# A change to a kernel

A Trainium2 kernel in Tile. Each change is traced through the code before it is run; then its result is given, and at the end why.

## The kernel

This version passes the check below. Parts that the changes do not touch are left out, as marked.

~~~python
from contextlib import ExitStack
import numpy as np
import concourse.bacc as bacc
import concourse.bass as bass
import concourse.tile as tile
from concourse import mybir
from concourse.bass_utils import run_bass_kernel_spmd
from concourse.masks import make_identity
F32 = mybir.dt.float32
F16 = mybir.dt.float16
BF16 = mybir.dt.bfloat16
I32 = mybir.dt.int32
F8 = mybir.dt.float8e4
AF = mybir.ActivationFunctionType
OP = mybir.AluOpType
# ... lines 16 to 20 left out
R = 64
# ... lines 22 to 24 left out
CA = 18
# ... lines 26 to 38 left out
class Dims:
    def __init__(self, N, E):
# ... lines 41 to 45 left out
        self.NA = -(-self.T // CA)
        self.NCH = -(-self.T // CT)
        self.TP = max(self.NA * CA, self.NCH * CT)
# ... lines 49 to 54 left out
        self.NG = self.ND * SB * self.GPB
        self.NQ = -(-(self.NG + 1) // 128)
        assert N % W == 0
    def tiles(self, c, size=CT):
# ... lines 59 to 87 left out
def pack(inp, spec):
    cols = []
    for _, w, rows in spec:
# ... lines 91 to 93 left out
        cols.append(c)
# ... lines 95 to 99 left out
def host_layout(inp, N, E):
# ... lines 101 to 107 left out
    tlast = np.append(dst[127::128], dst[-1:])[: d.T]
# ... lines 109 to 114 left out
    a = dict(
# ... lines 116 to 123 left out
        tspan=np.stack([pad(t, 128 * nq, 0).reshape(128, nq) for t in (tfirst, tlast)], axis=1),
        slot=np.repeat(pad(tfirst, d.NA * CA, BIG).reshape(d.NA, CA), SPAN, axis=1).T,
# ... lines 126 to 128 left out
        origins=np.array(
            [W * d.seg(c, CA) for c in range(d.NA)] + [W * d.seg(c, CT) for c in range(d.NCH)],
# ... lines 131 to 145 left out
class Gnn:
    def __init__(self, tc, N, E, ap, out, ctx):
        self.tc, self.nc, self.d, self.ap, self.out = tc, tc.nc, Dims(N, E), ap, out
        self.cp = ctx.enter_context(tc.tile_pool(name="cp", bufs=1))
        self.dr = ctx.enter_context(tc.tile_pool(name="dr", bufs=1, space=DRAM))
    def setup(self):
# ... lines 152 to 182 left out
        nc.vector.tensor_scalar(self.center, self.II, 1.0 / D, None, op0=OP.subtract)
# ... lines 184 to 199 left out
        self.off = const("off", [1, d.NA + d.NCH], I32)
# ... lines 201 to 225 left out
    def places(self, pool):
        nc, d, ap = self.nc, self.d, self.ap
        n = d.NA + d.NCH
# ... lines 229 to 237 left out
        nc.vector.tensor_tensor(off, t["bases"], t["origins"], op=OP.subtract)
# ... lines 239 to 242 left out
        nc.vector.tensor_tensor(f, t["basesx"], t["bases"], op=OP.subtract)
# ... lines 244 to 251 left out
        nc.vector.tensor_tensor(g, sp[:, 1, :], sp[:, 0, :], op=OP.subtract)
        nc.vector.tensor_scalar(g, g, float(SPAN - 1), None, op0=OP.is_gt)
        nc.vector.tensor_reduce(self.badcol[:, 21:22], g, axis=AX.X, op=OP.max)
    def prep(self, pp, pool):
# ... lines 256 to 272 left out
        at = pool.tile([128, NQ], I32, name="at")
        below(top[:, None, :].to_broadcast([128, NQ, RW]), cnt)
        nc.vector.tensor_scalar(at, cnt, 1.0, 0.0, op0=OP.subtract, op1=OP.max)
        yield
        for lev, table in ((0, ap["dmid"]), (1, ap["drows"])):
# ... lines 278 to 285 left out
            if lev == 0:
                t = pool.tile([128, NQ], F32, name="ridx")
                nc.vector.tensor_scalar(t, cnt, 1.0, 0.0, op0=OP.subtract, op1=OP.max)
# ... lines 289 to 291 left out
        nc.vector.scalar_tensor_tensor(rp, at, float(RW), cnt, op0=OP.mult, op1=OP.add)
# ... lines 293 to 305 left out
        nc.vector.tensor_tensor(gs, rpn, rpT, op=OP.subtract)
# ... lines 307 to 381 left out
    def keys(self, pool):
# ... lines 383 to 385 left out
        def load(i):
            sl = slice(i * q, min(d.T, i * q + q))
            t = []
            for k in ("src_n", "dst_n", "dstx_n"):
                t.append(pool.tile([128, q], I32, name="k" + k)[:, : sl.stop - sl.start])
                nc.scalar.dma_start(t[-1], ap[k][:, sl])
            return (sl, *t)
        def use(i, sl, s, t, u):
            n = sl.stop - sl.start
            hi = pool.tile([128, q], I32, name="khi", bufs=1)[:, :n]
            nc.vector.tensor_scalar(hi, s, 1.0 / BK, -0.498, op0=OP.mult, op1=OP.add)
            kl = pool.tile([128, q, 2], F32, name="kkl")[:, :n, :]
            nc.vector.scalar_tensor_tensor(
                kl[:, :, 0], t, float(d.NB), hi, op0=OP.mult, op1=OP.add
            )
            nc.vector.scalar_tensor_tensor(
                kl[:, :, 1], hi, float(-BK), s, op0=OP.mult, op1=OP.add
# ... lines 403 to 411 left out
        kp = pool.tile([128, pw, 2], F32, name="kp", bufs=1)
        nc.vector.memset(kp, float(1 << 22))
        full = npad // pw
        nc.scalar.dma_start(
            self.KL[e0 : e0 + full * pw, :].rearrange("(p t) v -> p t v", t=pw), kp[:full]
        )
        rest = npad - full * pw
        if rest:
            nc.scalar.dma_start(
                self.KL[e0 + full * pw :, :].rearrange("(p t) v -> p t v", t=rest), kp[:1, :rest]
# ... lines 422 to 434 left out
        for i, (k, p, n, j, of) in enumerate(pieces):
# ... lines 436 to 476 left out
                )
        return pv
    def rel_weights(self, Wr, pool, pp):
        nc = self.nc
        bas = [self.load_basis(q, pool, 8) for q in range(8)]
        yield
        for q in range(8):
            pv = self.products(bas[q], pp.tile([128, 512], F32, name="cps"), R // 2)
            nc.scalar.activation(
                Wr[:, :, 8 * q : 8 * q + 8].rearrange("i r o -> i o r"), pv, AF.Copy
            )
            yield
    def layer0(self, rest):
        nc, tc, d, ap = self.nc, self.tc, self.d, self.ap
        tp = tc.tile_pool
        with ExitStack() as c0:
            pool = lambda name, bufs, **k: c0.enter_context(tp(name=name, bufs=bufs, **k))
            self.one = pool("l0", 1)
            self.bp = pool("l0b", 2)
            self.gp = pool("l0g", 4)
            self.two = pool("l0t", 2)
            self.oh = pool("l0o", 8)
            self.segp = pool("l0s", 2)
            self.ps_s = pool("l0ps", 3, space=PSUM)
            self.pc = pool("l0pc", 3, space=PSUM)
            self.pm = pool("l0pm", 1, space=PSUM)
            self.layer0_chunks(rest)
    def layer0_chunks(self, rest):
        nc, tc, d, ap = self.nc, self.tc, self.d, self.ap
        NA, HR, NPAIR = d.NA, R // 2, CA // 2
        QT = QB * CA
        OHW = SPAN * HR
        tiles = lambda c: d.tiles(c, CA) if 0 <= c < NA else 0
        batch, G, X, S, OH = {}, {}, {}, {}, {}
        def load(b):
            sl = slice(b * QT, min(d.TP, b * QT + QT))
            n = sl.stop - sl.start
            t = {}
            for k, src, bufs in (("idx", "src_t", 2), ("et", "et_t", 1), ("dt", "dst_t", 1)):
                t[k] = self.bp.tile([128, QT], I32, name=k, bufs=bufs)[:, :n]
                nc.sync.dma_start(t[k], ap[src][:, sl])
            t["tb"] = self.bp.tile([128, QT], I32, name="tb", bufs=1)[:, :n]
            nc.sync.dma_start(t["tb"], ap["tfirst"][0:1, sl].to_broadcast([128, n]))
            t["w"] = self.bp.tile([128, QT], F32, name="wq")[:, :n]
            nc.sync.dma_start(t["w"], ap["w_t"][:, sl])
            batch[b] = t
        def work(b):
            t = batch[b]
            n = t["w"].shape[1]
            t["key"] = self.bp.tile([128, QT], F32, name="key")[:, :n]
            nc.vector.tensor_tensor(t["key"], t["dt"], t["tb"], op=OP.subtract)
            t["nodes"] = self.bp.tile([128, QT, SPAN], F16, name="nodes")[:, :n, :]
            nc.vector.tensor_tensor(
                t["nodes"], t["key"].unsqueeze(2).to_broadcast([128, n, SPAN]),
                self.iota16[:, None, :SPAN].to_broadcast([128, n, SPAN]), op=OP.is_equal,
            )
            nc.vector.scalar_tensor_tensor(
                t["key"], t["et"], float(SPAN), t["key"], op0=OP.mult, op1=OP.add
            )
            nc.vector.tensor_scalar(t["w"], t["w"], self.wscale[:, 0:1], None, op0=OP.mult)
        def col(c, k):
            o = c % QB * CA
            return batch[c // QB][k][:, o : o + tiles(c)]
        def gather(c):
            G[c] = self.gp.tile([128, CA, D], F32, name="G")
            ix = col(c, "idx")
            for j in range(tiles(c)):
                nc.gpsimd.indirect_dma_start(
                    out=G[c][:, j, :], out_offset=None, in_=ap["x"],
                    in_offset=bass.IndirectOffsetOnAxis(ap=ix[:, j : j + 1], axis=0),
                )
        def weigh(c, u):
            a, b = 6 * u, min(6 * u + 6, tiles(c))
            if a >= b:
                return
            if u == 0:
                X[c] = self.two.tile([128, CA, 2 * D], F16, name="X")
            g, hi, lo = G[c][:, a:b, :], X[c][:, a:b, 0:D], X[c][:, a:b, D : 2 * D]
            for j in range(a, b):
                nc.scalar.activation(
# ... lines 557 to 563 stand in the diff
            for j in pair(c, p):
                o = OH[c, j] = self.oh.tile([128, 2 * OHW], F16, name="OH")
                nc.vector.tensor_scalar(
                    o, self.iota16[:, : 2 * OHW], col(c, "key")[:, j : j + 1], None,
                    op0=OP.is_equal,
                )
        def sums(c, p):
            js = pair(c, p)
            if not js:
                return
            if p == 0:
                S[c] = self.two.tile([128, HR, CA * SPAN], F32, name="S")
            ps = self.ps_s.tile([128, 2, OHW], F32, name="ps")
            for i, j in enumerate(js):
                o = OH.pop((c, j))
                for part in range(2):
                    for h in range(2):
                        nc.tensor.matmul(
                            ps[D * h : D * h + D, i, :], X[c][:, j, D * part : D * part + D],
                            o[:, OHW * h : OHW * h + OHW], start=(part == 0), stop=(part == 1),
                        )
            n, a = len(js), 2 * SPAN * p
            nc.scalar.activation(
                S[c][:, :, a : a + n * SPAN].rearrange("i r (j k) -> i j r k", k=SPAN),
                ps[:, :n, :].rearrange("i j (r k) -> i j r k", k=SPAN), AF.Copy,
            )
        pp = self.pm.tile([128, D + 1 + 128], F32, name="pp")
        ph, pa, hs, sel = pp[:, 0 : D + 1], pp[: D + 1, D + 1 :], {}, {}
        def degrees(c):
            m = tiles(c) * SPAN
            if m:
                nc.tensor.matmul(
                    ph[:m, D:], col(c, "nodes").rearrange("p j k -> p (j k)"),
                    self.ones16, start=True, stop=True,
                )
        def multiply(c, i):
            m = tiles(c) * SPAN
            if not m:
                return
            for r in range(4 * i, 4 * i + 4):
                nc.tensor.matmul(
                    ph[:m, :D], S[c][:, r, :m], Wr[:, r, :], start=(r == 0), stop=(r == HR - 1)
                )
            if i == NPAIR - 2:
                del S[c]
                hs[c] = self.two.tile([CA * SPAN, D + 1], F32, name="hs")
                nc.scalar.activation(hs[c][:m], ph[:m, :], AF.Copy)
                sel[c] = self.two.tile([CA * SPAN, 128], F32, name="sel")
                nc.vector.tensor_scalar(
                    sel[c], self.iota[: CA * SPAN, :], slot[:, c : c + 1], None, op0=OP.is_equal
                )
        def place(c):
            m = tiles(c) * SPAN
            if m:
                nc.tensor.matmul(pa, hs.pop(c)[:m], sel.pop(c)[:m], start=True, stop=True)
        cur = [-1, None]
        def add(c):
            if not tiles(c):
                return
            while cur[0] < d.seg(c, CA):
                advance()
            off = nc.vector.value_load(
                self.off[0:1, c : c + 1], min_val=0, max_val=W + OVER - 128
            )
            a = cur[1][:, bass.ds(off, 128)]
            nc.vector.scalar_tensor_tensor(
                a, pa, self.unscale[: D + 1, :], a, op0=OP.mult, op1=OP.add
            )
        def advance():
            j, A = cur
            B = None
            if j + 1 < d.NS:
                B = self.segp.tile([D + 1, W + OVER], F32, name="A")
                if A is None:
                    nc.vector.memset(B, 0.0)
                else:
                    nc.vector.tensor_copy(B[:, 0:OVER], A[:, W:])
                    nc.vector.memset(B[:, OVER:], 0.0)
                xg[j + 1] = self.segment_load(j + 1, self.segp)
            if A is not None:
                nc.sync.dma_start(self.degd[0:1, W * j : W * j + W], A[D : D + 1, 0:W])
                todo.extend(
                    self.segment(j, A[:D, 0:W], xg.pop(j), self.segp, self.pm, A[D : D + 1, 0:W])
                )
            cur[0], cur[1] = j + 1, B
        xg, todo, late = {}, [], []
        count = None
        groups = list(range(d.NG))
        load(0)
        Wr = self.one.tile([128, HR, D], F32, name="Wr")
        slot = self.one.tile([CA * SPAN, NA], F32, name="slot")
        init, prep, counts = ExitStack(), ExitStack(), ExitStack()
        gather(0)
        ip = init.enter_context(tc.tile_pool(name="in", bufs=1))
        side = lambda name, bufs: prep.enter_context(
            tc.tile_pool(name=name, bufs=bufs, side="right")
        )
        prep_ = self.prep(self.pm, side("pr", 1))
        keys = self.keys(side("row", 2))
        weights = self.rel_weights(Wr, ip, self.pc)
        next(prep_)
        next(prep_)
        self.scales(ip, self.pm)
        work(0)
        gather(1)
        for u in range(2):
            weigh(0, u)
        while late:
            late.pop(0)[1]()
        onehots(0, 0)
        rest()
        def more():
            si = ip.tile([CA * SPAN, NA], I32, name="si")
            nc.scalar.dma_start(si, ap["slot"])
            bi = ip.tile([CA * SPAN, NA], I32, name="bi")
            nc.scalar.dma_start(bi, ap["bases"][0:1, :NA].to_broadcast([CA * SPAN, NA]))
            nc.vector.tensor_tensor(slot, si, bi, op=OP.subtract)
            nc.vector.tensor_scalar(slot, slot, self.kmod[: CA * SPAN, :], None, op0=OP.add)
            self.places(ip)
            init.close()
        for c in range(NA + 2):
            if (c + 4) % QB == 0 and (c + 4) * CA < d.T:
                load((c + 4) // QB)
            if (c + 3) % QB == 0 and (c + 3) * CA < d.T:
                work((c + 3) // QB)
            if tiles(c + 2):
                gather(c + 2)
            for i in range(NPAIR):
                if i < NPAIR - 1:
                    onehots(c, i + 1)
                else:
                    onehots(c + 1, 0)
                sums(c, i)
                if i:
                    multiply(c - 1, i - 1)
                else:
# ... lines 700 to 713 stand in the diff
                elif i in (4, 7):
                    weigh(c + 1, (i - 4) // 3)
                if todo and i % 3 == 2:
                    todo.pop(0)()
                if c == 0:
                    next(weights, None)
                if c == 0 and i == NPAIR - 1:
                    more()
                if i % 4 == 1 and prep_:
                    prep_ = None if next(prep_, 1) else prep_
                if keys and next(keys, 1):
                    keys = None
# ... lines 726 to 732 stand in the diff
            for f in todo:
                f()
            del todo[:]
        counts.close()
    def segment_load(self, j, pool):
        xg = pool.tile([D, W], F32, name="xg")
        self.nc.sync.dma_start(xg, self.ap["xT"][:, W * j : W * j + W])
        return xg
    def segment(self, j, A, xg, pool, pp, deg=None):
        nc, st = self.nc, {}
        def f0():
            st["h"] = pool.tile([D, W], F32, name="hr")
            nc.scalar.activation(st["h"], A, AF.Relu, bias=self.bias)
            st["ps"] = pp.tile([128, 512], F32, name="pt")
            nc.tensor.matmul(st["ps"][:D, :W], self.rw, xg, start=True, stop=True)
            for k in range(SB if deg is not None else 0):
                nc.tensor.matmul(
                    st["ps"][:BK, W + k : W + k + 1], deg[:, BK * k : BK * k + BK],
                    self.ones[D : D + 1, 0:1], start=True, stop=True,
                )
        def f1():
            st["r"] = pool.tile([D, W], F32, name="rr")
            nc.scalar.activation(st["r"], st["ps"][:D, :W], AF.Relu, bias=self.resb)
            if deg is not None:
                nc.scalar.activation(
                    self.deg[:, SB * j : SB * j + SB], st["ps"][:BK, W : W + SB], AF.Copy
                )
        def f2():
            h = st["h"]
            nc.vector.tensor_tensor(h, h, st["r"], op=OP.add)
            nc.vector.bn_stats(self.st[:, j, :], h)
            nc.sync.dma_start(self.yTd[:, W * j : W * j + W], h)
        return [f0, f1, f2]
    def norm(self, pool, y, out, n, tag=""):
        nc = self.nc
        s = pool.tile([BK, n], F32, name="lns" + tag)
        nc.vector.tensor_reduce(s, y, axis=AX.X, op=OP.add)
        nc.vector.tensor_scalar(s, s, 1.0 / D, None, op0=OP.mult)
        nc.vector.tensor_tensor(y, y, s.unsqueeze(2).to_broadcast([BK, n, D]), op=OP.subtract)
        q = pool.tile([BK, n, D], F32, name="lnq" + tag)
        nc.scalar.activation(q, y, AF.Square)
        v = pool.tile([BK, n], F32, name="lnv" + tag)
        nc.vector.tensor_reduce(v, q, axis=AX.X, op=OP.add)
        nc.vector.tensor_scalar(v, v, 1.0 / D, EPS, op0=OP.mult, op1=OP.add)
        nc.scalar.activation(v, v, AF.Sqrt)
        nc.vector.reciprocal(v, v)
        nc.vector.tensor_tensor(out, y, v.unsqueeze(2).to_broadcast([BK, n, D]), op=OP.mult)
    def split2(self, y, dst):
        nc = self.nc
        nc.scalar.activation(dst[:, :, 0:D], y, AF.Copy)
        nc.vector.tensor_tensor(dst[:, :, D : 2 * D], y, dst[:, :, 0:D], op=OP.subtract)
    def finish0(self, pool, wp, pp, pst, table=None, after=iter(())):
        nc, d, ap = self.nc, self.d, self.ap
        x1 = self.x1
        up, lo = slice(D, 128), slice(0, D)
        mv = pool.tile([D, 2], F32, name="mv0")
        nc.vector.bn_aggr(mv, self.st)
        rs = pool.tile([D, 2], F32, name="rs0")
        r, sh = rs[:, 0:1], rs[:, 1:2]
        nc.vector.tensor_scalar(r, mv[:, 1:2], EPS, None, op0=OP.add)
        nc.scalar.activation(r, r, AF.Sqrt)
        nc.vector.reciprocal(r, r)
        nc.vector.tensor_tensor(r, r, self.gamma[:D], op=OP.mult)
        nc.vector.tensor_tensor(sh, mv[:, 0:1], r, op=OP.mult)
        nc.vector.tensor_tensor(sh, self.beta[:D], sh, op=OP.subtract)
        ps = pst.tile([128, 512], F32, name="pt")[:, :2]
        nc.tensor.matmul(ps, self.I2, rs, start=True, stop=True)
        rs = pool.tile([128, 2], F32, name="rs1")
        nc.vector.tensor_copy(rs, ps)
        dg = pool.tile([128, D], F32, name="dg2")
        nc.vector.tensor_copy(dg[up], self.center[up])
        nc.vector.tensor_scalar(dg[lo], self.center[lo], rs[lo, 0:1], None, op0=OP.mult)
        if table is None:
            self.make_dinv(pool, pst)
        dx = pool.tile([BK, d.NB], F32, name="dx")
        nc.vector.tensor_scalar(dx, self.dinv, XS if table is None else 1.0, None, op0=OP.mult)
        for p0 in range(0, d.NS, 2):
            p1 = min(d.NS, p0 + 2)
            n, sl, m = SB * (p1 - p0), slice(SB * p0, SB * p1), slice(W * p0, W * p1)
            yx = wp.tile([128, 2 * W], F32, name="yx")[:, : W * (p1 - p0)]
            nc.sync.dma_start(yx[lo], self.yTd[:, m])
# ... lines 814 to 844 left out
    def spread(self, src2, src2d, first, epilogue, todo, seen=None):
        nc, d = self.nc, self.d
        NB, HB = d.NB, d.NB // 4
        held = []
        def run():
            todo.pop(0)[1]()
        tail = self.uncounted(src2, src2d, epilogue, todo, held)
        ntail = d.T - d.CD * CA
        pace = min(1 / 4.6, ntail / max(1, d.ND * NB - first - 20))
        done = 0
        for s in range(d.ND):
            ps = self.pm.tile([128, 512], F32, name="mps")
            for quarter in range(4):
# ... lines 858 to 869 left out
                for h in range(HB):
                    hi = quarter * HB + h
                    if hi % (14 if s else 7) == 6 and todo:
                        run()
                    while s == 0 and any(j == hi // SB for j, _ in todo):
                        run()
                    nc.tensor.matmul(
                        ps[:, :W].rearrange("p (s d) -> p s d", d=BK), src2[:, hi, :],
                        C[:, :, h, :], start=(hi == 0), stop=(hi == NB - 1),
                    )
                    while done < (NB * s + hi - first) * pace:
# ... lines 881 to 893 left out
    def uncounted(self, src2, src2d, epilogue, todo, held):
        nc, d = self.nc, self.d
        cur = [d.ND - 2, None]
        G = {}
        def gather(c):
            n = d.tiles(c, CA) if c < d.NA else 0
# ... lines 900 to 907 left out
        def advance():
# ... lines 909 to 920 left out
            if A is not None:
                if j == d.ND - 1:
                    held.append(A[:, 0:W])
                else:
                    todo.append((j, lambda: own(j, A)))
# ... lines 926 to 936 left out
        for c in range(d.CD, d.NA):
# ... lines 938 to 960 left out
    def edges1(self, pool):
        nc, d, ap = self.nc, self.d, self.ap
        nc_ = d.NA - d.CD
        sl = slice(d.CD * CA, d.NA * CA)
# ... lines 965 to 969 left out
        nc.sync.dma_start(b, ap["bases"][0:1, d.CD : d.NA].to_broadcast([128, nc_]))
        v = self.tdl.rearrange("p (c j) -> p c j", j=CA)
        nc.vector.tensor_tensor(
            v, v.bitcast(I32), b.unsqueeze(2).to_broadcast([128, nc_, CA]), op=OP.subtract
# ... lines 974 to 1088 left out
    def layer2(self):
        nc, tc, d = self.nc, self.tc, self.d
        with ExitStack() as c1:
            pool = lambda name, bufs, **k: c1.enter_context(tc.tile_pool(name=name, bufs=bufs, **k))
# ... lines 1093 to 1099 left out
    def layer2_chunks(self):
# ... lines 1101 to 1103 left out
        def advance():
# ... lines 1105 to 1114 left out
            if A is not None:
                todo.extend(self.segment2(j, A[:, 0:W], ready.pop(j), self.segp, self.p2))
            cur[0], cur[1] = j + 1, B
        for c in range(d.NCH):
# ... lines 1119 to 1123 left out
            for u0 in range(0, n, UT):
# ... lines 1125 to 1127 left out
                G = self.gp.tile([128, UT, H], F32, name="G2")
# ... lines 1129 to 1134 left out
                at = self.two.tile([DE, UT * 128], F32, name="at")
# ... lines 1136 to 1162 left out
                def scatter(G=G, S=S, m=m, u0=u0, n=n, pacc=pacc, c=c):
# ... lines 1164 to 1168 left out
                    if u0 + m == n:
                        while cur[0] < d.seg(c, CT):
                            advance()
                        off = nc.vector.value_load(
                            self.off[0:1, d.NA + c : d.NA + c + 1],
# ... lines 1174 to 1177 left out
                pend.append(scatter)
                if len(pend) > 1:
                    pend.pop(0)()
                if todo:
                    todo.pop(0)()
# ... lines 1183 to 1207 left out
    def segment2(self, j, A, ready, pool, pp):
# ... lines 1209 to 1227 left out
        def f1():
# ... lines 1229 to 1231 left out
            nc.vector.tensor_tensor(y, y, wide(m), op=OP.subtract)
# ... lines 1233 to 1256 left out
    def slow_sum(self, width, messages, gp, sp, pq):
# ... lines 1258 to 1265 left out
        with tc.For_i(0, d.NCH, 1) as c:
# ... lines 1267 to 1269 left out
            nc.vector.tensor_tensor(
                di, dc.unsqueeze(2).to_broadcast([128, CT, 128]),
                self.iota[:, None, :128].to_broadcast([128, CT, 128]), op=OP.subtract,
# ... lines 1273 to 1291 left out
    def general(self):
        nc, tc, d, ap = self.nc, self.tc, self.d, self.ap
        NB, tp = d.NB, tc.tile_pool
# ... lines 1295 to 1301 left out
        def messages0(c, dc, gp):
            s, e, w = chunk("src_t", c, gp), chunk("et_t", c, gp), chunk("w_t", c, gp, F32)
            nc.vector.scalar_tensor_tensor(s, s, float(R), e, op0=OP.mult, op1=OP.add)
            G = gp.tile([128, CT, D + 1], F32, name="sG")
# ... lines 1306 to 1311 left out
        def messages1(table):
            def f(c, dc, gp):
                s = chunk("src_t", c, gp)
                G = gp.tile([128, CT, D], F32, name="sG")
# ... lines 1316 to 1318 left out
        def messages2(c, dc, gp):
# ... lines 1320 to 1326 left out
            G = gp.tile([128, CT, H], F32, name="sG2")
# ... lines 1328 to 1339 left out
        def summed(width, messages):
            with ExitStack() as c1:
                gp = c1.enter_context(tp(name="sg", bufs=1))
                sp = c1.enter_context(tp(name="ss", bufs=2))
                pq = c1.enter_context(tp(name="sq", bufs=2, space=PSUM))
                self.pre_ps = c1.enter_context(tp(name="sq2", bufs=2, space=PSUM))
                self.slow_sum(width, messages, gp, sp, pq)
        with ExitStack() as c1:
            zp = c1.enter_context(tp(name="sz", bufs=2))
            one = c1.enter_context(tp(name="sz1", bufs=1))
            pp = c1.enter_context(tp(name="szp", bufs=3, space=PSUM))
            self.rel_table(zt, one, zp, pp)
        nk = -(-d.N // 128)
        with ExitStack() as c0:
            aggp = c0.enter_context(tp(name="saggp", bufs=1))
# ... lines 1355 to 1358 left out
            with ExitStack() as c1:
                pool = c1.enter_context(tp(name="sd", bufs=1))
                zp = c1.enter_context(tp(name="sdz", bufs=2))
                pp = c1.enter_context(tp(name="sdp", bufs=2, space=PSUM))
# ... lines 1363 to 1367 left out
            with ExitStack() as c1:
                pool = c1.enter_context(tp(name="sf0", bufs=1))
                wp = c1.enter_context(tp(name="sf0w", bufs=1))
                pp = c1.enter_context(tp(name="sf0p", bufs=4, space=PSUM))
                pst = c1.enter_context(tp(name="sf0s", bufs=1, space=PSUM))
                self.finish0(pool, wp, pp, pst, table=Xd)
            for table, stages in ((Xd, 1), (Md, 2)):
                summed(D, messages1(table))
                with ExitStack() as c1:
                    ep = c1.enter_context(tp(name="sep", bufs=2))
                    pe = c1.enter_context(tp(name="spe", bufs=2, space=PSUM))
# ... lines 1379 to 1413 left out
            with ExitStack() as c1:
                pool = c1.enter_context(tp(name="sf2", bufs=2))
                pp = c1.enter_context(tp(name="sf2b", bufs=2, space=PSUM))
# ... lines 1417 to 1420 left out
    def rel_table(self, zt, one, zp, pp):
# ... lines 1422 to 1424 left out
        lo, up = slice(0, D), slice(D, 2 * D)
        for q in range(8):
# ... lines 1427 to 1432 left out
            nc.scalar.activation(to(M1, lo), pv[lo], AF.Copy)
            nc.scalar.activation(to(M3, up), pv[up], AF.Copy)
            r = zp.tile([2 * D, 8, R], F32, name="wr")
            nc.vector.tensor_tensor(r, pv, w1, op=OP.subtract)
# ... lines 1437 to 1439 left out
            nc.vector.tensor_tensor(to(M3, lo), r[lo], w2[lo], op=OP.subtract)
        M1, M3 = (t.rearrange("i r o -> i (r o)") for t in (M1, M3))
        ztn = zt.rearrange("(n r) o -> n (r o)", r=R)
        with self.tc.For_i(0, d.NB, 1) as b:
            xg = zp.tile([2 * D, BK], F32, name="xgz")
            for p in (lo, up):
# ... lines 1446 to 1449 left out
            nc.vector.tensor_copy(x3[lo], x1[lo])
            nc.vector.tensor_tensor(xg, xg, x1, op=OP.subtract)
            x2 = zp.tile([2 * D, BK], BF16, name="zx2")
            nc.scalar.activation(x2, xg, AF.Copy)
            nc.vector.tensor_tensor(x3[up], xg[up], x2[up], op=OP.subtract)
# ... lines 1455 to 1457 left out
                for i, (xs, ws) in enumerate(((x1, M1), (x2, M1), (x3, M3))):
                    for u in range(2):
                        c = 1024 * q + 512 * u
                        nc.tensor.matmul(
                            ps[:BK, 512 * u : 512 * u + 512], xs, ws[:, c : c + 512],
                            start=(i == 0), stop=(i == 2),
                        )
                nc.vector.tensor_copy(zb[:BK, 1024 * q : 1024 * q + 1024], ps[:BK, :])
            nc.sync.dma_start(ztn[bass.ds(b * BK, BK), :], zb[:BK, :])
    def run(self):
        nc, tc, d, ap = self.nc, self.tc, self.d, self.ap
        NB, tp = d.NB, tc.tile_pool
        rest = self.setup()
        with tc.manual_schedule():
            self.layer0(rest)
        with ExitStack() as c2:
            l1 = ExitStack()
            pool = lambda name, bufs, **k: l1.enter_context(tp(name=name, bufs=bufs, **k))
            l1p = pool("l1", 1)
            self.x1 = l1p.tile([BK, NB, D], F32, name="x1")
            self.M2 = l1p.tile([BK, NB, 2 * D], F16, name="M2")
            seen = l1p.tile([BK, SB * NB * BK // 80], I32, name="seen")
            nc.vector.memset(seen, 0)
            self.cin, self.tg, self.ta, self.ts = (
                pool("cin", 3), pool("l1g", 3), pool("l1a", 2), pool("l1o", 24)
            )
            self.pm, self.pt = pool("pm", 2, space=PSUM), pool("pt1", 1, space=PSUM)
            self.edges1(l1p)
            todo = []
            with tp(name="l1x", bufs=1, side="right") as l1x:
                self.X2 = l1x.tile([BK, NB, 2 * D], F16, name="X2")
                one = self.spread(
                    self.X2, self.X2d, NB, lambda s, ps, A: self.first_conv(s, ps, A, ep, pe),
                    todo, seen,
                )
                with ExitStack() as c1:
                    p0 = c1.enter_context(tp(name="f0", bufs=1))
                    wp = c1.enter_context(tp(name="f0w", bufs=3))
                    pp = c1.enter_context(tp(name="f0p", bufs=4, space=PSUM))
                    pst = c1.enter_context(tp(name="f0s", bufs=1, space=PSUM))
                    self.finish0(p0, wp, pp, pst, after=one)
                ep, pe = pool("ep", 2), pool("pe1", 4, space=PSUM)
                for _ in one:
                    pass
            l2p = c2.enter_context(tp(name="l2", bufs=1, side="right"))
            for i, _ in enumerate(self.spread(
                self.M2, self.M2d, NB, lambda s, ps, A: self.second_conv(s, ps, A, ep, pe), todo,
                seen,
            )):
                if i == NB:
                    self.edges2(l2p, ep)
            while todo:
                todo.pop(0)[1]()
            self.flag(pe, l1p, seen)
            l1.close()
            self.layer2()
        bad = nc.values_load(self.bad[0:1, 0:1], min_val=0, max_val=1)
        with tc.If(bad > 0):
            self.general()
    def edges2(self, pool, ep):
        nc, d, ap = self.nc, self.d, self.ap
        zq = ep.tile([128, H], F32, name="zq")
        nc.vector.memset(zq, 0.0)
        nc.scalar.dma_start(self.Qd[d.N :, :], zq)
        self.srci = pool.tile([128, d.TP], I32, name="srci")
        self.dl = pool.tile([128, d.TP], F32, name="dl")
        self.bp2 = pool.tile([128, d.NCH], F32, name="bp2")
        self.base2 = pool.tile([1, d.NCH], I32, name="base2")
        nc.sync.dma_start(self.srci, ap["src_t"])
        nc.sync.dma_start(self.base2, ap["bases"][0:1, d.NA :])
        b = ep.tile([128, d.NCH], I32, name="b2c")
        nc.sync.dma_start(b, ap["bases"][0:1, d.NA :].to_broadcast([128, d.NCH]))
        nc.vector.tensor_scalar(self.bp2, b, self.iotap[:, 0:1], None, op0=OP.add)
        nc.sync.dma_start(self.dl.bitcast(I32), ap["dst_t"])
        n = d.NCH * CT
        v = self.dl[:, :n].rearrange("p (c j) -> p c j", j=CT)
        nc.vector.tensor_tensor(
            v, v.bitcast(I32), b.unsqueeze(2).to_broadcast([128, d.NCH, CT]), op=OP.subtract
        )
class Counts:
# ... lines 1538 to 1544 stand in the diff
        self.pointers(0)
    def pointers(self, i):
        a = i * self.per
        if a < self.g.d.NG:
            self.ptr[i] = self.kp.tile([1, self.per], I32, name="rp5", bufs=3)
            self.g.nc.sync.dma_start(self.ptr[i], self.g.rp5d[0:1, a : a + self.per])
    def diagonal(self):
        C, b = self.done
        v = C[:BK, b, :]
        self.g.nc.vector.tensor_tensor(
            v, v, self.g.ident8[:BK, :BK], op=OP.add, saturate=False
        )
        self.writes = [(C.rearrange("p h d -> p (h d)"), b, i) for i in range(10)]
    def write(self):
        Cf, b, i = self.writes.pop(0)
        a, e = i * self.n8, min(self.g.d.NB * BK, (i + 1) * self.n8)
        self.g.nc.sync.dma_start(self.g.Cd[b // SB][:, b % SB, a:e], Cf[:BK, a:e])
    def group(self, g):
        nc, d = self.g.nc, self.g.d
        i, r = divmod(g, self.per)
        if r == 0:
            self.pointers(i + 1)
        off = nc.sync.value_load(self.ptr[i][0:1, r : r + 1], min_val=0, max_val=d.KLR - 256)
        t = self.kp.tile([128, 2, 2], F32, name="kt", bufs=24)
        nc.sync.dma_start(t, self.g.KL[bass.ds(off, 256), :].rearrange("(p j) v -> p j v", j=2))
        n, m = GQ * d.NB, []
        for j in range(2):
            hm = self.kp.tile([128, n], BF16, name="hm")
            nc.vector.tensor_scalar(
                hm, self.g.iota16[:, :n], t[:, j, 0:1], float(-n * g),
                op0=OP.subtract, op1=OP.is_equal,
            )
            lm = self.kp.tile([128, 128], BF16, name="lm")
            nc.vector.tensor_scalar(
                lm, self.g.iota16[:, :128], t[:, j, 1:2], None, op0=OP.is_equal
            )
            m.append((lm, hm))
        self.finish()
        self.waiting = (g, m)
    def finish(self):
        if self.waiting is None:
            return
        nc, d = self.g.nc, self.g.d
# ... lines 1588 to 1596 stand in the diff
        ps = self.g.pc.tile([128, 512], F32, name="cps")[:, : GQ * d.NB]
        for j, (lm, hm) in enumerate(m):
            nc.tensor.matmul(ps, lm, hm, start=(j == 0), stop=(j == 1))
        nc.scalar.activation(
            self.C[:, :, GQ * k : GQ * k + GQ].rearrange("p h d -> p d h"),
            ps.rearrange("p (d h) -> p d h", h=d.NB), AF.Copy, scale=CS, saturate=False,
        )
        if k == d.GPB - 1:
            self.done = (self.C, b)
    def end(self):
        self.finish()
        self.diagonal()
        while self.writes:
            self.write()
def gnn(tc, N, E, ap, out):
    with ExitStack() as ctx:
        Gnn(tc, N, E, ap, out, ctx).run()
def kernel(**inputs):
    inp = {k: np.asarray(v) for k, v in inputs.items()}
    N, E = inp["x"].shape[0], inp["src"].shape[0]
    arrays = host_layout(inp, N, E)
    nc = bacc.Bacc("TRN2", target_bir_lowering=False, num_devices=1)
    aps = {
        k: nc.dram_tensor("in_" + k, a.shape, mybir.dt.from_np(a.dtype), kind="ExternalInput").ap()
        for k, a in arrays.items()
    }
    out = nc.dram_tensor("out", (BK, N // BK * D), F32, kind="ExternalOutput").ap()
    with tile.TileContext(nc) as tc:
        gnn(tc, N, E, aps, out)
    r = run_bass_kernel_spmd(nc, [{"in_" + k: a for k, a in arrays.items()}], core_ids=[0])
    o = r.results[0]["out"]
    return np.ascontiguousarray(o.reshape(BK, N // BK, D).transpose(1, 0, 2)).reshape(N, D)
~~~

## The check

Each version is built for the chip and then run in the instruction-level simulator with its race detector on. The run must end, and the outputs must be finite and agree with the reference within bounds. A version can fail by a data race, a semaphore race, a deadlock, NaN or inf, wrong values, a read of memory that it has not written, or a refusal by the build. The simulator fills memory that was never written with NaN and refuses most reads of bytes that still belong to an earlier tile. Tile gives a tile its slot at its first write; tiles of one tag take their slots in the order in which the code first writes them, while other ready work may be reordered; a deadlock over slots is found when the kernel is built.

## Change 1, to the kernel above

~~~diff
--- before.py
+++ after.py
@@ -557,7 +557,7 @@
                     G[c][:, j, :], G[c][:, j, :], AF.Copy, scale=col(c, "w")[:, j : j + 1]
                 )
             nc.scalar.activation(hi, g, AF.Copy)
-            late.append([2, lambda: nc.vector.tensor_tensor(lo, g, hi, op=OP.subtract)])
+            late.append([3, lambda: nc.vector.tensor_tensor(lo, g, hi, op=OP.subtract)])
         def pair(c, p):
             return list(range(2 * p, min(2 * p + 2, tiles(c))))
         def onehots(c, p):
@@ -700,14 +700,14 @@
                     place(c - 2)
                     degrees(c - 1)
                 if count:
-                    left = max(0, (NA - 8 - c) * NPAIR - i)
+                    left = max(0, (NA - 6 - c) * NPAIR - i)
                     while len(groups) > count.pace * left:
                         count.group(groups.pop(0))
                 if late:
                     late[0][0] -= 1
                     if late[0][0] < 0:
                         late.pop(0)[1]()
-                if i == 3:
+                if i == 7:
                     add(c - 2)
                 if i == 1:
                     weigh(c, 2)
@@ -726,7 +726,7 @@
                 if c and not (prep_ or keys or count):
                     prep.close()
                     count = Counts(self, counts)
-                    count.pace = d.NG / ((NA - 8 - c) * NPAIR - i)
+                    count.pace = d.NG / ((NA - 6 - c) * NPAIR - i)
         count.end()
         while cur[0] < d.NS:
             advance()
@@ -1538,7 +1538,7 @@
     def __init__(self, g, stack):
         self.g = g
         self.cpool = stack.enter_context(g.tc.tile_pool(name="l0c", bufs=2))
-        self.kp = stack.enter_context(g.tc.tile_pool(name="l0k", bufs=10))
+        self.kp = stack.enter_context(g.tc.tile_pool(name="l0k", bufs=14))
         self.waiting, self.writes, self.ptr = None, [], {}
         self.per = 4 * g.d.GPB
         self.n8 = -(-g.d.NB * BK // 10)
@@ -1588,9 +1588,9 @@
         g, m = self.waiting
         self.waiting = None
         b, k = divmod(g, d.GPB)
-        if b and k == 2:
+        if b and k == 6:
             self.diagonal()
-        if k > 2 and k % 2 and self.writes:
+        if k > 6 and self.writes:
             self.write()
         if k == 0:
             self.C = self.cpool.tile([128, d.NB, BK], F8, name="C")
~~~

### Trace

1. The diff, in order.
- `late.append([3, ...])`: the deferred subtraction that writes `lo` of `X[c]` from `G[c]` and `hi` gets a larger countdown. Tags touched: `X` (pool `l0t`, 2 slots), `G` (pool `l0g`, 4 slots).
- `left` and `count.pace`: constant 8 becomes 6, so groups are spread over more steps.
- `add(c - 2)` moves from i == 3 to i == 7. It reads `pa`, columns 65 to 192 of the one PSUM tile `pp`.
- `l0k` default bufs go from 10 to 14; this concerns tags `hm` and `lm` (`kt` and `rp5` carry their own bufs).
- `diagonal` moves from k == 2 to k == 6, and `write` runs at every k > 6 instead of odd k > 2.

2. Countdown, passing value first. Let t = 9c + i, since the diagram of pairs gives NPAIR = 18 // 2 = 9. In a step the order is onehots, sums, multiply or place, count, late, add, weigh. Pushes come at 9c+1 for (c,2), 9c+4 for (c+1,0) and 9c+7 for (c+1,1), each after that step's `late` handling. `late[0][0] -= 1` lowers the head only. With 2, an entry takes three decrements: pushed at 1 it pops at 4, pushed at 4 it pops at 7, pushed at 7 it pops at 10. Production and consumption are both three per nine steps, so the list does not grow.

3. Countdown with 3. Four decrements are needed and only the head counts down. Push at 1 pops at 5. Push at 4 becomes head after 5, is lowered at 6, 7, 8, 9, and pops at 9. Push at 7 pops at 13, push at 10 at 17, push at 13 at 21. Three entries arrive every nine steps and need twelve steps. In general (c,2) pops at 12c+5 and (c,0) pops at 12c-3. Is there another drain in the loop? `while late: late.pop(0)[1]()` stands before the loop only, so none is printed inside it. The backlog grows by three steps per chunk.

4. Does a reader come before the write? `sums(1, 0)` is emitted at t = 9, ahead of that step's `late` block. It reads `X[c][:, j, D * part : D * part + D]` with part = 1 and j = 0, 1. The subtraction for (1,0) is emitted at t = 9 but after it. So the matmul reads the `lo` half of `X[1]` with no earlier write of those columns in this tile. Dependencies follow the traced order, so nothing puts the write first. That is a read of unwritten bytes if the program gets as far as being run.

5. Does the backlog also hit the slots? `X` has two slots, so `X[c+2]` needs `X[c]` released, and a release depends on all accessors. `X[c+2]` is first written by the Copy to `hi` in `weigh(c+2, 0)` at t = 9(c+1)+4 = 9c+13. The last subtraction of `X[c]` is traced at 12c+5. For c = 2 that is 29 against 31, in order. For c = 3 it is 41 against 40: the first write of `X[5]` comes before the last accessor of `X[3]`. `layer0` runs under `tc.manual_schedule()`, whose exact treatment is not printed, so the question is whether a cycle exists even with engines free of each other.

6. Take c = 5. ScalarE reaches the Copy into `X[7]` at t = 58 and waits for the release of `X[5]`. That release needs the VectorE subtraction (5,2), traced at t = 65. The Trainium skill (PSUM page) describes the ScalarE and VectorE queues as strict FIFO. Behind the Copy stand the ScalarE evacuations of `ps` at t = 59 and later. `l0ps` has 3 slots: the sums of 59, 60 and 61 can run, while those of 62 need the slot of 59 and stall. `OH` has 8 slots, four pairs: pairs for sums 62, 63, 64 and 65 fill them. At t = 65 VectorE has `onehots` for sums 66 ahead of the subtraction, and it needs the slots of sums 62. Those wait for the ScalarE evacuation at 59, which waits behind the Copy, which waits for the subtraction. The cycle is closed.

7. Could reordering avoid it? Same-tag tiles are first written in code order. Other ready work may move, so a scheduler might lift the subtraction (its inputs are ready) ahead of `onehots`. Under a manual order that freedom is not to be expected. The lag 3c - 8 keeps growing with c. `G` adds a second form: `gather(c+4)` is traced at 9c+18, and the subtraction reading `G[c]` at 12c+5, later from c = 5 on.

8. Is NA large enough? `Dims` values for N and E are left out. The pace divisor `(NA - 8 - c) * NPAIR - i` in the passing code, with c at least 1 when `Counts` is made, needs NA of 10 or more to be positive. Chunks 5 and 7 therefore exist.

9. The `add` move. `place(c-2)` and `degrees(c-1)` write at i = 0 with start=True, and `multiply` accumulates into columns 0 to 63 from i = 1 to 8. No start=True on `pp` falls between r = 0 and r = 31, so no has_written bits are lost. `pa` is overwritten only by the next `place`, one step group later, and Tile serializes the two engines on the bank. At c = NA+1 the last `add(NA-1)` still runs at i = 7. `todo` then pops f0 at i = 8, f1 and f2 in the next chunk. No fault is seen.

10. Counts. `pace` and `left` use the same 6, so the groups finish by about c = NA-6, before `count.end()`. `diagonal` at k = 6 follows `self.done` set at the previous block's last k, and C has two slots; ten writes take k = 7 to 16. GPB is left out. If writes remained, `self.writes` would be replaced; the old rule needed k up to 21, the new only up to 16, so it is looser. The `hm` and `lm` growth is at most 4 × (1024 + 256) = 5120 bytes, with n no larger than the 512-column PSUM tile; the total cannot be formed.

11. Weighing. Two faults follow from the countdown of 3: a matmul reading `lo` before its subtraction from chunk 1, and slot waits on `X` (then `G`) that depend on later-traced accessors. The first would show only in the simulator. The second is found while the kernel is built, so it should be met first. The expected outcome is a slot deadlock at build, with the unwritten read as the alternative should the builder find a way around it.

Verdict before the run: it deadlocks (chance of passing: 2 in 100).

### Result

The version deadlocked.

~~~text
DeadlockException: Deadlock detected!
Tile G_4137 (needed by I-4140, InstDMACopy from kernel.py::544) is waiting for a slot of tag 'G' (without tag= or offset=, a tile's tag is its name) of pool 'l0g' (bufs=4); all of that tag's slots are held by G_1890, G_2453, G_3017, G_3578.
Tile X_3892 (needed by I-3899, InstActivation from kernel.py::559) is waiting for a slot of tag 'X' (without tag= or offset=, a tile's tag is its name) of pool 'l0t' (bufs=2); all of that tag's slots are held by X_2767, X_3338.
Tile cps_4045 (needed by I-4046, InstMatmult from kernel.py::1599) is waiting for a slot of tag 'cps' (without tag= or offset=, a tile's tag is its name) of pool 'l0pc' (bufs=3); all of that tag's slots are held by cps_3937, cps_3979, cps_4003.
Tile OH_4282 (needed by I-4283, InstTensorScalarPtr from kernel.py::566) is waiting for a slot of tag 'OH' (without tag= or offset=, a tile's tag is its name) of pool 'l0o' (bufs=8); all of that tag's slots are held by OH_4007, OH_4009, OH_4067, OH_4069, OH_4192, OH_4194, OH_4233, OH_4235.
If the tiles on a line above must be live at the same time, raise bufs= for their tag or give some of them another tag.
  line 1624, in kernel: with tile.TileContext(nc) as tc:
~~~

## Trying a fix

Steps 3, 5 and 6 hold: X_3892 (bufs=2) and OH_4282 (bufs=8) are the two ends of the cycle, while G_4137 and cps_4045 also wait. The fault is `late[0][0] -= 1` ageing only the head; ageing every entry supplies a bounded delay and keeps the 3.

~~~diff
--- before.py
+++ after.py
@@ -705,5 +705,6 @@
                         count.group(groups.pop(0))
                 if late:
-                    late[0][0] -= 1
+                    for entry in late:
+                        entry[0] -= 1
                     if late[0][0] < 0:
                         late.pop(0)[1]()
~~~

Entries pushed at i = 1, 4 and 7 now pop at i = 5, at 8 and at 2 of the next chunk, each one step before `sums` reads those columns at 6, 0 and 3. The backlog and the unwritten read both vanish. The remaining risk was hidden by the deadlock: GPB of at least 17 for ten writes, likely since the old rule needed 22. It weighs little. Chance of passing: 87 in 100.

The patched version passed the check.

The pass confirms ageing every entry: it cures the fault, adds no extra order and keeps the whole change, giving up only slack, as each subtraction is traced one step before its first reader. Nothing ran on a chip. Start value 2 beside the head-only countdown is another place to mend, untested with the rest of the change. The forecast's GPB count leans on left-out lines; the other hunks were tested only together.

## Why change 1 failed

Tile hands a slot on only after every access traced on its tile. With head-only ageing from 3, three entries need twelve steps and only nine pass, so that last access falls behind the next first write of the tag, and the engines, if held to code order by `tc.manual_schedule()`, can close a cycle; that they kept code order here is inferred. Before the change, three steps per entry against three entries per nine steps left no backlog.

On a chip. The build stops while the instructions are being ordered, so no program exists and nothing reaches a chip.

The trace in hindsight. One detail of step 6 is off: it stops the matmuls at the sums of 62 for want of a `ps` slot. The message lists no `ps` wait, and cps_4045 lies between the OH pairs opened at 61 and 62, so the matmul queue stopped at a `cps` tile of step 61. The cycle closes all the same, since that wait hangs on the same ScalarE queue. Steps 3, 5 and, that detail apart, 6 decided the case. The result settles step 7's doubt: no reordering saved the build, though that step had guessed at `manual_schedule()`. The unwritten read of step 4 was never run by itself. The patched version lacks it: the subtraction for (1,0), pushed at 4, is traced at 8, before `sums(1, 0)` at 9. Step 8 inferred the size of NA without the left-out `Dims` lines, and the deadlock supports it.

To carry over. When a countdown on a deferred-work list changes and only the head ages, compare steps per entry times entries pushed per chunk with the steps in a chunk. Then compare the traced time of the deferred access with its first reader and with the next first write to its slot.
